# A change to a kernel

A Trainium2 kernel in raw Bass. Each change is traced through the code before it is run; then its result is given, and at the end why.

## The inputs

From the reference program:

~~~python
kernel_name = 'mk_rec_standalone_d1_rec_r8_160dc5'
~~~

The reference program's inputs, by name, type and shape:

~~~text
r_items: int32 [512, 50]
r_inputs: int32 [512, 50]
r_alias_inputs: int32 [512, 50]
L0_rec_item_features: float32 [12501, 128]
L0_rec_adj_row: int32 [150000]
L0_rec_adj_col: int32 [150000]
L0_rec_adj_val: float32 [150000]
L0_rec_emb: float32 [12501, 128]
L0_rec_w_1: float32 [256, 128]
L0_rec_w_2: float32 [128, 1]
L0_rec_glu1_w: float32 [128, 128]
L0_rec_glu1_b: float32 [128]
L0_rec_glu2_w: float32 [128, 128]
~~~

## The kernel

This version passes the check below. Parts that the changes do not touch are left out, as marked.

~~~python
from contextlib import ExitStack
import concourse.bass as bass
from concourse import mybir
ALU = mybir.AluOpType
ACT = mybir.ActivationFunctionType
AX_X = mybir.AxisListType.X
F32 = mybir.dt.float32
BF16 = mybir.dt.bfloat16
I32 = mybir.dt.int32
U8 = mybir.dt.uint8
P = 128
W_K = 12.0
EPS = 1e-12
LAYERS = 2
def ge(eng, sem, value):
    if isinstance(value, int) and value <= 0:
        return
    eng.wait_ge(sem, value)
def recommender_program(nc, items, inputs, alias, features, adj_row, adj_col, adj_val, emb,
                        w_1, w_2, glu1_w, glu1_b, glu2_w, out):
    B, L = items.shape
    N, D = emb.shape
    E = adj_row.shape[0]
    BT = B // P
    BUCKET = 256
    NB = -(-N // BUCKET)
    ROWS = NB * BUCKET
    COLS = E // P
    TAIL = E - COLS * P
    C = 8
    SG = 8
    GR = -(-(COLS + 1) // (C * SG))
    R = 4
    NK = -(-(SG * C * P + NB * (R - 1)) // (R * P))
    LC = NK * R
    Q = 4
    ECOLS = (GR * SG + Q) * C
    T = 24
    NT = -(-((E + GR * NB * (R - 1) + NB * (P - 1)) // P) // T) * T
    NST = NT // T
    FAR = float(2 ** 20)
    SR, PR = 8, 4
    assert NST % 2 == 0 and SG % Q == 0 and D == P and 0 < TAIL < P and T % SR == 0 and SR % PR == 0
    LOOP = 2 * min(NST // 2 - 1, L // 2, NB // 2)
    LG = 4
    NG = -(-L // LG)
    NR = 4
    NS = -(-N // 512)
    REM = N - (NS - 1) * 512
    assert 2 * NG >= NS
    TP = 32
    TC = [T * (NST * n // 3) for n in range(4)]
    FITS = "a tile's bucket id counts the buckets that begin at or before it, less one: 0 to NB - 1"
    assert T % 4 == 0 and T <= TP and max(TC[n + 1] - TC[n] for n in range(3)) <= 512 and NB <= 64
    with ExitStack() as ctx:
        def sb(name, shape, dt=F32):
            return ctx.enter_context(nc.sbuf_tensor(name, shape, dt))
        def sem(name):
            return ctx.enter_context(nc.semaphore(name))
        slots = nc.dram_tensor("sorted_edges", [NT * P // R, 2 * R], F32).ap()
        table1 = nc.dram_tensor("table1", [ROWS, D], F32).ap()
        combined = nc.dram_tensor("combined", [ROWS, D], F32).ap()
        acc = sb("acc", [P, ROWS])
        big = sb("big", [P, ROWS])
        ring = sb("ring", [P, 2 * L * D])
        at = [0]
        def carve(base, words, dt=F32):
            v = base[:, at[0]:at[0] + words]
            at[0] += words
            return v if dt == F32 else v.bitcast(dt)
        e_row = carve(big, ECOLS, I32)
        e_col = carve(big, ECOLS, I32)
        bkt_i = carve(big, ECOLS, I32)
        col_f = carve(big, ECOLS)
        e_val = carve(big, ECOLS)
        bkt = carve(big, ECOLS // 2, BF16)
        code = carve(big, ECOLS)
        at_c = big[:, 0:Q * C * 2 * LC].rearrange("p (h t w n) -> p h t w n", h=Q, t=C, w=2)
        assert Q * C * 2 * LC <= 4 * ECOLS
        block_at = carve(big, NK * P)
        iota_c = carve(big, LC * C // 2, BF16).rearrange("p (c t) -> p c t", t=C)
        hot_c = carve(big, Q * LC * C // 2, BF16).rearrange("p (h c t) -> p h c t", h=Q, t=C)
        assert at[0] <= ROWS
        at[0] = 0
        tile_iota = carve(ring, NT)
        tile_ge = carve(ring, NT // 2, BF16)
        oh1 = ring[:, at[0]:at[0] + Q * NB * C // 2].bitcast(BF16).rearrange("p (h b t) -> p h b t", h=Q, t=C)
        at_p = carve(ring, Q * C * P).rearrange("p (h t n) -> p h t n", h=Q, t=C)
        begun = carve(ring, NK * P)
        gofs = carve(ring, GR * NB).rearrange("p (g b) -> p g b", g=GR)
        delta = carve(ring, GR * (NB + 1)).rearrange("p (g b) -> p g b", g=GR)
        dstep = carve(ring, GR * (NB + 1)).rearrange("p (g b) -> p g b", g=GR)
        rank = carve(ring, NB * C).rearrange("p (b t) -> p b t", t=C)
        assert at[0] <= 2 * L * D
        sorted_rows = big[:, 0:-(-NT // P) * 2 * P].rearrange("p (m s w) -> p m s w", w=2, s=P)
        at[0] = 0
        m_lo = carve(ring, NT)
        m_val = carve(ring, NT)
        m_col = carve(ring, NT, I32)
        m_code = ring[:, at[0]:at[0] + NT].bitcast(I32)
        msg = carve(ring, 2 * T * D).rearrange("p (s d) -> p s d", d=D)
        onehot = carve(ring, SR * BUCKET).rearrange("p (s r) -> p s r", r=BUCKET)
        assert at[0] <= 2 * L * D
        at[0] = 0
        nh1 = carve(big, L * P)
        xT = carve(big, 2 * LG * P).rearrange("p (s n) -> p s n", s=2)
        ysum = carve(big, 2 * LG * P).rearrange("p (s n) -> p s n", s=2)
        nh2 = carve(big, 2 * LG * P).rearrange("p (s n) -> p s n", s=2)
        hsum = carve(big, 4 * D).rearrange("p (s d) -> p s d", s=4)
        hrow = carve(big, D)
        hsT = carve(big, P)
        bias2 = carve(big, P)
        beta = carve(big, L)
        sess = carve(big, 4 * D).rearrange("p (s d) -> p s d", s=4)
        selT = carve(big, P)
        junk = carve(big, D)
        rown = carve(big, 8)
        normed = carve(big, NR * 2 * D).rearrange("p (s q d) -> p s q d", s=NR, q=2)
        assert at[0] <= ROWS
        seq = ring[:, :].rearrange("p (h l d) -> p h l d", h=2, l=L)
        stage = sb("stage", [P, 4 * 512 * 2])
        ostage = stage[:, :].rearrange("p (s n) -> p s n", s=4)
        gnr = sb("gnr", [P, 2, 2, D])
# ... lines 124 to 130 left out
        gate = sb("gate", [P, 3])
        toti = sb("toti", [P, NB], I32)
        toti2 = sb("toti2", [P, NB], I32)
        sqj = sb("sqj", [P, 2, D])
        tot = sb("tot", [P, NB])
# ... lines 136 to 140 left out
        at[0] = 0
        counts = [carve(stage, GR * NB, dt).rearrange("p (g b) -> p g b", b=NB) for dt in (F32, I32, F32, F32)]
        gcnt, gpad_i, gpad, gcum = counts
        lstart = sb("lstart", [P, GR + 1, NB + 1])
# ... lines 145 to 147 left out
        block_id = sb("block_id", [P, NK])
        block_to = sb("block_to", [P, NK], I32)
        iota_p = sb("iota_p", [P, P], BF16)
        moved = sb("moved", [P, LC, 2])
        mlo = sb("mlo", [P, 2 * T])
        mval = sb("mval", [P, 2 * T])
        cring = sb("cring", [P, 2 * T], I32)
        startc = sb("startc", [P, 1])
        tile_id = sb("tile_id", [1, NST * TP], U8)
        base = sb("base", [P, 2, NB])
        oh = sb("oh", [P, 2, NB, C], BF16)
        posf = sb("posf", [P, C])
        posi = sb("posi", [P, C], I32)
        place_i = sb("place_i", [P, 3, C], I32)
        place_p = sb("place_p", [P, 2, C], BF16)
        place_c = sb("place_c", [P, 2, C], BF16)
        idle = sb("idle", [P, Q])
        it_i = sb("it_i", [P, BT, L], I32)
        al_i = sb("al_i", [P, BT, L], I32)
        in_i = sb("in_i", [P, BT, L], I32)
        it_f = sb("it_f", [P, BT, L])
        it_n = sb("it_n", [P, BT, L])
        al_f = sb("al_f", [P, BT, L])
        mask = sb("mask", [P, BT, L])
        maskn = sb("maskn", [P, BT, L])
        mcnt = sb("mcnt", [P, BT])
        mrec = sb("mrec", [P, BT])
        sidf = sb("sidf", [P, L, BT])
        sidi = sb("sidi", [P, L, BT], I32)
        junkl = sb("junkl", [P, BT, L])
        ssq = sb("ssq", [P, 2 * NB])
        ginv = sb("ginv", [P, 2 * NB])
        w1a = sb("w1a", [D, D])
        w1b = sb("w1b", [D, D])
        w2c = sb("w2c", [D, 1])
        g1 = sb("g1", [D, D])
        g2 = sb("g2", [D, D])
        g1T = sb("g1T", [D, D])
        g2T = sb("g2T", [D, D])
        b1c = sb("b1c", [D, 1])
        erow = sb("erow", [L, D])
        eT = sb("eT", [D, L])
        posb = sb("posb", [D, L])
        bank = [ctx.enter_context(nc.psum_tensor(f"bank{i}", [P, 512], F32)) for i in range(8)]
        def in_bank(bt, k, q):
            return bank[q + (2 * (k % 2) if bt == 0 else 0)]
        def octv(b):
            return bank[b][:, 0:NB * C].rearrange("p (b t) -> p b t", t=C)
        s_edge = sem("s_edge")
        s_sess = sem("s_sess")
        s_wts = sem("s_wts")
        s_cst = sem("s_cst")
        s_gate = sem("s_gate")
        s_init = sem("s_init")
        s_zero = sem("s_zero")
        s_v = sem("s_v")
        s_oh1 = sem("s_oh1")
        s_h = sem("s_h")
        s_red = sem("s_red")
        s_ls = sem("s_ls")
        s_lc = sem("s_lc")
        s_lcc = sem("s_lcc")
        s_tge = sem("s_tge")
        s_toff = sem("s_toff")
        s_oh = sem("s_oh")
        s_base = sem("s_base")
        s_rank = sem("s_rank")
        s_rel = sem("s_rel")
        s_hc = sem("s_hc")
        s_hp = sem("s_hp")
        s_val = sem("s_val")
        s_pm = sem("s_pm")
        s_bg = sem("s_bg")
        s_dst = sem("s_dst")
        s_to = sem("s_to")
        s_gev = sem("s_gev")
        s_sct = sem("s_sct")
        s_free = sem("s_free")
        s_mtr = sem("s_mtr")
        s_mtc = sem("s_mtc")
        s_mta = sem("s_mta")
        s_meta = sem("s_meta")
        s_mr = sem("s_mr")
        s_mrdy = sem("s_mrdy")
        s_g = [sem(f"s_g{u}") for u in range(2 * T)]
        s_S = sem("s_S")
        s_mm = sem("s_mm")
        s_acc = sem("s_acc")
        s_t1 = sem("s_t1")
        s_t1a = sem("s_t1a")
        s_t1v = sem("s_t1v")
        s_t1w = sem("s_t1w")
        s_eld = sem("s_eld")
        s_fld = sem("s_fld")
        s_fz = sem("s_fz")
        s_ec = sem("s_ec")
        s_eT = sem("s_eT")
        s_ea = sem("s_ea")
        s_t2 = sem("s_t2")
        s_g2r = sem("s_g2r")
        s_ssq = sem("s_ssq")
        s_cmb = sem("s_cmb")
        s_cw = sem("s_cw")
        s_wT = sem("s_wT")
        s_wTc = sem("s_wTc")
        s_pos = sem("s_pos")
        s_posc = sem("s_posc")
        s_sqv = sem("s_sqv")
        s_nrm = sem("s_nrm")
        s_gi = sem("s_gi")
        s_gn = sem("s_gn")
        s_gnT = sem("s_gnT")
        s_gnc = sem("s_gnc")
        s_sid = sem("s_sid")
        s_sq = s_g[0:2 * NG]
        s_x = sem("s_x")
        s_xc = sem("s_xc")
        s_hs = sem("s_hs")
        s_hT = sem("s_hT")
        s_z = sem("s_z")
        s_th = sem("s_th")
        s_hsc = sem("s_hsc")
        s_p2 = sem("s_p2")
        s_b2 = sem("s_b2")
        s_y = sem("s_y")
        s_ya = sem("s_ya")
        s_sg = sem("s_sg")
        s_bt = sem("s_bt")
        s_bm = sem("s_bm")
        s_ss = sem("s_ss")
        s_sn = sem("s_sn")
        s_sT = sem("s_sT")
        s_sTc = sem("s_sTc")
        s_sc = sem("s_sc")
        s_sca = sem("s_sca")
        s_scv = sem("s_scv")
        s_out = [sem(f"s_out{i}") for i in range(4)]
        block = ctx.enter_context(nc.Block())
        GRP = 7
        assert NB % GRP == 0
        emb_full = N // P
        emb_rest = N - emb_full * P
        tab = [t.rearrange("(g p) d -> p g d", p=P) for t in (table1, combined)]
        big_rows = big[:, :].rearrange("p (g d) -> p g d", d=D)
        acc_rows = acc[:, :].rearrange("p (g d) -> p g d", d=D)
        ring_rows = ring[:, 0:ROWS].rearrange("p (g d) -> p g d", d=D)
        @block.sync
        def _(sp):
            sp.wait_ge(s_init, 3)
            for n, (dst, src) in enumerate(((e_row, adj_row), (e_col, adj_col), (e_val, adj_val))):
                sp.dma_start(dst[:, 0:COLS], src[0:COLS * P].rearrange("(p t) -> p t", t=COLS)).then_inc(s_edge, 16)
                sp.dma_start(dst[0:TAIL, COLS:COLS + 1],
                             src[COLS * P:E].rearrange("(p t) -> p t", t=1)).then_inc(s_edge, 16)
            sp.wait_ge(s_cst, 1)
            sp.dma_start(slots.rearrange("(p x) w -> p (x w)", p=P), acc[:, 0:NT * 2]).then_inc(s_zero, 16)
            sp.wait_ge(s_free, GR + 2)
            lines = slots.rearrange("(j x) w -> j (x w)", x=P // R)
            full = NT // P
            sp.dma_start(big[:, 0:full * 2 * P].rearrange("p (m w) -> p m w", m=full),
                         lines[0:full * P, :].rearrange("(m p) w -> p m w", p=P)).then_inc(s_meta, 16)
            sp.dma_start(big[0:NT - full * P, full * 2 * P:(full + 1) * 2 * P], lines[full * P:NT, :]
                         ).then_inc(s_meta, 16)
            for r in range(NB // GRP):
                sp.wait_ge(s_t1a, (GRP * (r + 1) + 1) // 2)
                sp.wait_ge(s_t1v, (GRP * (r + 1)) // 2)
                a, b = 2 * GRP * r, 2 * GRP * (r + 1)
                sp.dma_start(tab[0][:, a:b, :], big_rows[:, a:b, :]).then_inc(s_t1w, 16)
            sp.wait_ge(s_t1w, 16 * (NB // GRP))
            sp.dma_start(big_rows[:, 0:emb_full, :],
                         emb[0:emb_full * P, :].rearrange("(g p) d -> p g d", p=P)).then_inc(s_eld, 16)
            sp.wait_ge(s_fz, 1)
            sp.dma_start(big_rows[0:emb_rest, emb_full, :], emb[emb_full * P:N, :]).then_inc(s_eld, 16)
            sp.wait_ge(s_ec, NB)
            sp.dma_start(big_rows[0:emb_rest, emb_full, :], features[emb_full * P:N, :]).then_inc(s_fld, 16)
            sp.dma_start(big_rows[:, 0:emb_full, :],
                         features[0:emb_full * P, :].rearrange("(g p) d -> p g d", p=P)).then_inc(s_fld, 16)
            for r in range(NB // GRP):
                sp.wait_ge(s_cmb, GRP * (r + 1))
                a, b = 2 * GRP * r, 2 * GRP * (r + 1)
                sp.dma_start(tab[1][:, a:b, :], ring_rows[:, a:b, :]).then_inc(s_cw, 16)
            for bt in range(BT):
                for q in range(-(-NS // 2)):
                    m = (-(-NS // 2)) * bt + q
                    sp.wait_ge(s_sca, m + 1)
                    if 2 * q + 1 < NS:
                        sp.wait_ge(s_scv, (NS // 2) * bt + q + 1)
                    a, b = 1024 * q, min(1024 * q + 1024, N)
                    sp.dma_start(out[bt * P:(bt + 1) * P, a:b], ostage[:, m % 4, 0:b - a]).then_inc(s_out[m % 4], 16)
            total = (-(-NS // 2)) * BT
            for i in range(4):
                sp.wait_ge(s_out[i], 16 * ((total - i + 3) // 4))
        @block.gpsimd
        def _(pool):
            pool.memset(acc[:, :], 0.0).then_inc(s_cst, 1)
            pool.memset(gate[:, :], 0.0).then_inc(s_gate, 1)
            pool.memset(ones[:, :], 1.0).then_inc(s_cst, 1)
            pool.memset(ident[:, :], 0.0).then_inc(s_cst, 1)
            pool.memset(onesb[:, :], 1.0).then_inc(s_cst, 1)
            pool.iota(iota_r[:, :], [[1, BUCKET]], base=0, channel_multiplier=0,
                      allow_small_or_imprecise_dtypes=True).then_inc(s_cst, 1)
            pool.iota(iota_bc[:, :, :], [[1, NB], [0, C]], base=0, channel_multiplier=0,
                      allow_small_or_imprecise_dtypes=True).then_inc(s_cst, 1)
            pool.iota(iota_l[:, :], [[1, L]], base=0, channel_multiplier=0,
                      allow_small_or_imprecise_dtypes=True).then_inc(s_cst, 1)
            pool.iota(tile_iota[:, :], [[1, NT]], base=0, channel_multiplier=0,
                      allow_small_or_imprecise_dtypes=True).then_inc(s_cst, 1)
            pool.iota(iota_p[:, :], [[R, P]], base=0, channel_multiplier=0,
                      allow_small_or_imprecise_dtypes=True).then_inc(s_cst, 1)
            pool.iota(iota_c[:, :, :], [[1, LC], [0, C]], base=0, channel_multiplier=0,
                      allow_small_or_imprecise_dtypes=True).then_inc(s_cst, 1)
            pool.iota(block_at[:, :], [[R, NK * P]], base=0, channel_multiplier=0,
                      allow_small_or_imprecise_dtypes=True).then_inc(s_cst, 1)
            pool.iota(block_id[:, :], [[P, NK]], base=0, channel_multiplier=1,
                      allow_small_or_imprecise_dtypes=True).then_inc(s_cst, 1)
            pool.wait_ge(s_cst, 12)
            pool.affine_select(out=ident[:, :], in_=ident[:, :], compare_op=ALU.not_equal, fill=1.0, base=0,
                               pattern=[[-1, P]], channel_multiplier=1).then_inc(s_cst, 1)
            pool.affine_select(out=lower[:, :], in_=onesb[:, :], compare_op=ALU.is_gt, fill=0.0, base=0,
                               pattern=[[1, P]], channel_multiplier=-1).then_inc(s_cst, 1)
            def opened(n, waits):
                pool.wait_ge(s_gate, n + 1)
                for s, v in waits:
                    ge(pool, s, v)
                pool.tensor_tensor(gate[:, 0:1], gate[:, 1:2], gate[:, 1:2], ALU.add).then_inc(s_gate, 1)
            pool.sem_inc(s_free, 2)
            pool.wait_ge(s_zero, 16)
            with pool.Fori(0, GR) as g:
                opened(g, [(s_gev, g + 2), (s_to, g + 1)])
                for k in range(NK):
                    pool.indirect_dma_start(slots, bass.IndirectOffsetOnAxis(block_to[:, k:k + 1], 0),
                                            moved[:, k * R:(k + 1) * R, :].rearrange("p r w -> p (r w)"), None,
                                            bounds_check=NT * P // R - 1, oob_is_err=False).then_inc(s_sct, 16)
# ... lines 380 to 382 left out
            def gather_step(layer, source, c, h):
                opened(GR + NST * layer + c, [(s_mr, NST * layer + c + 1)])
                for u in range(T):
                    s = h * T + u
                    pool.indirect_dma_start(msg[:, s, :], None, source,
                                            bass.IndirectOffsetOnAxis(cring[:, s:s + 1], 0)).then_inc(s_g[s], 16)
            for layer, source in enumerate((emb, table1)):
                if layer:
                    pool.wait_ge(s_t1w, 16 * (NB // GRP))
                for c in range(2):
                    gather_step(layer, source, c, c)
                with pool.Fori(1, NST // 2) as i:
                    for h in range(2):
                        gather_step(layer, source, 2 * i + h, h)
            pool.wait_ge(s_cw, 16 * (NB // GRP))
            pool.wait_ge(s_sid, 1)
            for bt in range(BT):
# ... lines 400 to 402 left out
                for l in range(L):
                    pool.indirect_dma_start(seq[:, half, l, :], None, combined,
                                            bass.IndirectOffsetOnAxis(sidi[:, l, bt:bt + 1], 0)
                                            ).then_inc(s_sq[half * NG + l // LG], 16)
        @block.scalar
        def _(act):
# ... lines 409 to 423 left out
            def evacuate():
                act.copy(moved[:, :, :].rearrange("p c w -> p w c"),
                         bank[4][:, 0:2 * LC].rearrange("p (w c) -> p w c", w=2)).then_inc(s_gev, 1)
            act.wait_ge(s_init, 5)
            with act.Fori(0, GR) as g:
                for s in range(SG):
# ... lines 430 to 433 left out
                    for t in range(C):
# ... lines 435 to 438 left out
                        for q, what in enumerate((code, e_val)):
                            last = act.activation(at_c[:, r, t, q, :], hot_c[:, r, :, t], ACT.Copy,
                                                  scale=what[:, bass.ds(n * C + t, 1)])
                        last.then_inc(s_val, 1)
            act.wait_ge(s_pm, SG * GR + 4)
# ... lines 444 to 449 left out
            def fetch(layer, c, h):
                ge(act, s_mm, NT * layer + T * (c - 1))
                act.copy(mlo[:, h * T:(h + 1) * T], m_lo[:, bass.ds(c * T, T)])
                act.copy(mval[:, h * T:(h + 1) * T], m_val[:, bass.ds(c * T, T)])
                act.copy(cring[:, h * T:(h + 1) * T], m_col[:, bass.ds(c * T, T)]).then_inc(s_mr, 1)
            act.wait_ge(s_mrdy, 1)
            act.wait_ge(s_mta, -(-NT // P))
            for c in range(2):
                fetch(0, c, c)
            with act.Fori(1, NST // 2) as i:
                for h in range(2):
                    fetch(0, 2 * i + h, h)
# ... lines 462 to 467 left out
            def emb_rows(c, h):
                act.wait_ge(s_eT, c + 1)
                act.copy(idle[:, h:h + 1], ones[:, 0:1])
                act.copy(gnr[:, h, :, :], big_rows[:, bass.ds(2 * c, 2), :]).then_inc(s_ec, 1)
            with act.Fori(0, LOOP // 2) as i:
                for h in range(2):
                    emb_rows(2 * i + h, h)
                    fetch(1, 2 * i + h + 2, h)
            for c in range(LOOP, max(NB, NST - 2)):
                if c < NB:
                    emb_rows(c, c % 2)
                if c + 2 < NST:
                    fetch(1, c + 2, c % 2)
            for g in range(NB):
                act.wait_ge(s_t2, g + 1)
                act.copy(acc[:, 2 * D * g:2 * D * (g + 1)], bank[5 + g % 2][:, 0:2 * D]).then_inc(s_g2r, 1)
            act.wait_ge(s_g2r, NB)
            for g in range(0, NB, 2):
                for q in range(2):
                    ge(act, s_ssq, g + q - 1)
                    act.activation(sqj[:, q, :], acc[:, (2 * g + q) * D:(2 * g + q + 1) * D], ACT.Square,
                                   scale=1.0 / (LAYERS + 1), accum_out=ssq[:, 2 * g + q:2 * g + q + 1]
                                   ).then_inc(s_ssq, 1)
            act.wait_ge(s_ssq, 2 * ((NB + 1) // 2))
            act.wait_ge(s_sqv, 1)
            act.activation(ginv[:, :], ssq[:, :], ACT.Sqrt).then_inc(s_nrm, 1)
            act.wait_ge(s_gi, 3)
            for g in range(NB):
                ge(act, s_gnT, g - NR + 1)
                for q in range(2):
                    last = act.activation(normed[:, g % NR, q, :], acc[:, (2 * g + q) * D:(2 * g + q + 1) * D], ACT.Copy,
                                          scale=ginv2[:, 2 * g + q:2 * g + q + 1])
                last.then_inc(s_gn, 1)
            def tanh_step(bt, k):
                m, w = NG * bt + k, min(LG, L - LG * k)
                act.wait_ge(s_z, m + 1)
                ge(act, s_y, NG * (bt - 1) + k + 1)
                for j in range(w):
                    l = LG * k + j
                    last = act.activation(nh1[:, l * P:(l + 1) * P], in_bank(bt, k, 1)[:, j * P:(j + 1) * P],
                                          ACT.Tanh, bias=posb[:, L - 1 - l:L - l])
                last.then_inc(s_th, 1)
            def read_in(bt, k):
                if bt >= BT:
                    return
                m, w = NG * bt + k, min(LG, L - LG * k)
                if k < NG:
                    act.wait_ge(s_x, m + 1)
                    ge(act, s_z, m - 1)
                    act.copy(xT[:, m % 2, 0:w * P], in_bank(bt, k, 0)[:, 0:w * P]).then_inc(s_xc, 1)
                if k:
                    tanh_step(bt, k - 1)
            for k in range(NG + 1):
                read_in(0, k)
            for w in range(BT + 1):
                for k in range(NG):
                    if w < BT:
                        m, n = NG * w + k, min(LG, L - LG * k) * P
                        act.wait_ge(s_ya, m + 1)
                        ge(act, s_bt, m - 1)
                        act.activation(nh2[:, m % 2, 0:n], ysum[:, m % 2, 0:n], ACT.Sigmoid).then_inc(s_sg, 1)
                    read_in(w + 1, k)
                    if w and 2 * k < NS:
                        m = (-(-NS // 2)) * (w - 1) + k
                        n = 512 if 2 * k < NS - 1 else REM
                        act.wait_ge(s_sc, NS * (w - 1) + 2 * k + 1)
                        ge(act, s_out[m % 4], 16 * (m // 4))
                        act.copy(ostage[:, m % 4, 0:n], bank[5][:, 0:n]).then_inc(s_sca, 1)
                read_in(w + 1, NG)
                if w < BT:
                    act.wait_ge(s_sn, 5 * w + 1)
                    act.activation(rown[:, 1:2], rown[:, 0:1], ACT.Sqrt).then_inc(s_sn, 1)
        @block.vector
        def _(dve):
            dve.memset(e_row[:, COLS:ECOLS], -1).then_inc(s_init, 1)
            dve.memset(e_col[:, COLS:ECOLS], 0).then_inc(s_init, 1)
            dve.memset(e_val[:, COLS:ECOLS], 0.0).then_inc(s_init, 1)
            dve.memset(lstart[:, GR, :], 0.0).then_inc(s_init, 1)
            dve.memset(place_p[:, 1, :], 0.0)
            dve.memset(at_p[:, 2, :, :], 0.0)
            dve.memset(place_c[:, 1, :], 0.0).then_inc(s_init, 1)
            chain = [0]
            def link(ins):
                chain[0] += 1
                ins.then_inc(s_v, 1)
                dve.wait_ge(s_v, chain[0])
            dve.wait_ge(s_edge, 96)
            dve.wait_ge(s_init, 5)
            link(dve.tensor_single_scalar(bkt_i, e_row, BUCKET.bit_length() - 1, ALU.arith_shift_right))
            link(dve.tensor_copy(bkt, bkt_i))
            dve.sem_inc(s_red, 1)
            dve.wait_ge(s_cst, 14)
            def count_step(n, q):
                dve.wait_ge(s_h, n + 1)
                dve.tensor_tensor(oh1[:, q, :, :], iota_bc[:, :, :],
                                  bkt[:, bass.ds(n * C, C)].unsqueeze(1).broadcast_to([P, NB, C]),
                                  ALU.is_equal).then_inc(s_oh1, 1)
            for q in range(Q):
                count_step(q, q)
            with dve.Fori(0, GR) as g:
                for s in range(SG):
                    count_step(SG * g + s + Q, s % Q)
                dve.wait_ge(s_h, SG * (g + 1) + Q)
                dve.tensor_copy(gcnt[:, bass.ds(g, 1), :], bank[4][:, 0:NB].unsqueeze(1)).then_inc(s_red, 1)
            dve.wait_ge(s_red, GR + 1)
            link(dve.tensor_scalar(gpad_i[:, :, :], gcnt[:, :, :], float(R - 1), None, ALU.add))
            link(dve.tensor_single_scalar(gpad_i[:, :, :], gpad_i[:, :, :], -R, ALU.bitwise_and))
            link(dve.tensor_copy(gpad[:, :, :], gpad_i[:, :, :]))
            for g in range(GR):
                last = dve.tensor_tensor_scan(gcum[:, g, :], ones[:, 0:NB], gpad[:, g, :], 0.0, ALU.mult, ALU.add)
            link(last)
            dve.tensor_copy(lstart[:, 0:GR, NB:NB + 1], gcum[:, :, NB - 1:NB])
            link(dve.tensor_tensor(lstart[:, 0:GR, 0:NB], gcum[:, :, :], gpad[:, :, :], ALU.subtract))
            link(dve.tensor_reduce(tot[:, :], gpad[:, :, :].rearrange("p g b -> p b g"), AX_X, ALU.add))
            link(dve.tensor_scalar(toti[:, :], tot[:, :], float(P - 1), None, ALU.add))
            link(dve.tensor_single_scalar(toti2[:, :], toti[:, :], P.bit_length() - 1, ALU.arith_shift_right))
            link(dve.tensor_copy(ntile[:, :], toti2[:, :]))
            link(dve.tensor_tensor_scan(cum[:, :], ones[:, 0:NB], ntile[:, :], 0.0, ALU.mult, ALU.add))
            link(dve.tensor_tensor(start[:, :], cum[:, :], ntile[:, :], ALU.subtract))
            link(dve.tensor_scalar(gofs[:, 0, :], start[:, :], float(P), None, ALU.mult))
            for g in range(1, GR):
                link(dve.tensor_tensor(gofs[:, g, :], gofs[:, g - 1, :], gpad[:, g - 1, :], ALU.add))
            dve.memset(delta[:, :, NB:NB + 1], FAR)
            link(dve.tensor_tensor(delta[:, :, 0:NB], gofs[:, :, :], lstart[:, 0:GR, 0:NB], ALU.subtract))
            link(dve.tensor_scalar(delta[:, :, :], delta[:, :, :], 1.0 / R, None, ALU.mult))
            dve.tensor_copy(dstep[:, :, 0:1], delta[:, :, 0:1])
            dve.tensor_tensor(dstep[:, :, 1:NB + 1], delta[:, :, 1:NB + 1], delta[:, :, 0:NB], ALU.subtract).then_inc(s_ls, 1)
            link(dve.tensor_tensor_reduce(picked[0:NB, :], start[0:NB, :], ident[0:NB, 0:NB], 1.0, 0.0,
                                          ALU.mult, ALU.add, startc[0:NB, :]))
            dve.tensor_scalar(tile_ge[0:NB, :], tile_iota[0:NB, :], startc[0:NB, 0:1], None, ALU.is_ge).then_inc(s_tge, 1)
            dve.wait_ge(s_lc, 1)
            dve.tensor_copy(lscol[:, :], bank[5][0:NB + 1, 0:GR])
            dve.tensor_copy(dscol[:, :], bank[5][0:NB + 1, GR:2 * GR]).then_inc(s_lcc, 1)
            dve.wait_ge(s_tge, 2)
            ids = tile_id[:, :].rearrange("o (c w) -> o c w", w=TP)
            for n in range(3):
                a, b = TC[n], TC[n + 1]
                dve.tensor_scalar(ids[:, a // T:b // T, 0:T],
                                  bank[5 + n][0:1, 0:b - a].rearrange("o (c w) -> o c w", w=T), -1.0, None,
                                  ALU.add).then_inc(s_toff, 1)
            link(dve.tensor_single_scalar(bkt_i, e_row, BUCKET - 1, ALU.bitwise_and))
            link(dve.tensor_scalar(col_f, e_col, 0.0, float(N - 1), ALU.max, ALU.min))
# ... lines 610 to 612 left out
            def build(n, h):
                dve.tensor_tensor(oh[:, h, :, :], iota_bc[:, :, :],
                                  bkt[:, bass.ds(n * C, C)].unsqueeze(1).broadcast_to([P, NB, C]),
                                  ALU.is_equal).then_inc(s_oh, 1)
            def hot_columns(n, r):
                dve.wait_ge(s_val, C * n + 1)
                dve.tensor_tensor(hot_c[:, r, :, :], iota_c[:, :, :],
                                  place_c[:, r % 2, :].unsqueeze(1).broadcast_to([P, LC, C]), ALU.is_equal).then_inc(s_hc, 1)
            def hot_partitions(n, r, part):
                t = slice(part * C // 2, (part + 1) * C // 2)
                if part == 0:
                    dve.wait_ge(s_pm, n + 1)
                dve.tensor_tensor(at_p[:, r, t, :], iota_p[:, :].unsqueeze(1).broadcast_to([P, C // 2, P]),
                                  place_p[:, r % 2, t].unsqueeze(2).broadcast_to([P, C // 2, P]),
                                  ALU.is_equal).then_inc(s_hp, 1)
            def sort_step(g, s, v):
# ... lines 629 to 632 left out
                else:
                    dve.tensor_copy(base[:, 1 - h, :], lstart[:, bass.ds(g + 1, 1), 0:NB].rearrange("p o b -> p (o b)")
                                    ).then_inc(s_base, 1)
                dve.tensor_tensor(rank[:, :, :], octv(h), oh[:, h, :, :], ALU.mult).then_inc(s_rel, 1)
# ... lines 637 to 653 left out
            def targets(g, part):
                if part == 0:
                    dve.tensor_copy(dsnow[:, :], dscol[:, bass.ds(g, 1)])
                    dve.tensor_scalar(begun[0:NB + 1, :], block_at[0:NB + 1, :], lscol[:, bass.ds(g, 1)], None,
                                      ALU.is_ge).then_inc(s_bg, 1)
                else:
                    dve.wait_ge(s_dst, g + 1)
                    dve.wait_ge(s_free, g + 2)
                    dve.tensor_tensor(block_to[:, :], bank[7][:, 0:NK], block_id[:, :], ALU.add).then_inc(s_to, 1)
            v0 = chain[0]
            dve.wait_ge(s_lcc, 1)
            dve.sem_inc(s_rel, 2)
            dve.tensor_copy(base[:, 0, :], lstart[:, 0, 0:NB]).then_inc(s_base, 1)
            build(0, 0)
            build(1, 1)
            dve.sem_inc(s_val, Q * C + 1)
            dve.sem_inc(s_hp, 2)
            with dve.Fori(0, GR) as g:
                for s in range(SG):
                    sort_step(g, s, v0 + 4 * (SG * g + s))
                    if s == 1:
                        targets(g, 0)
                    if s == SG - 1:
                        targets(g, 1)
            chain[0] = v0 + 4 * SG * GR
            dve.wait_ge(s_v, chain[0])
            hot_columns(SG * GR, Q - 1)
            hot_partitions(SG * GR, Q - 1, 0)
            hot_partitions(SG * GR, Q - 1, 1)
            for m in range(-(-NT // P)):
                w = min(P, NT - P * m)
                dve.wait_ge(s_mtr, m + 1)
                dve.tensor_copy(m_code[:, m * P:m * P + w], bank[m % 2][:, 0:w]).then_inc(s_mtc, 1)
            dve.wait_ge(s_mtc, -(-NT // P))
            dve.tensor_single_scalar(m_col, m_code, BUCKET.bit_length() - 1, ALU.arith_shift_right)
            link(dve.tensor_single_scalar(m_code, m_code, BUCKET - 1, ALU.bitwise_and))
            dve.tensor_copy(m_lo, m_code).then_inc(s_mrdy, 1)
            def one_hot(u):
                dve.tensor_scalar(onehot[:, u % SR, :], iota_r[:, :], mlo[:, u:u + 1], mval[:, u:u + 1],
                                  ALU.is_equal, ALU.mult).then_inc(s_S, 1)
            def session_inputs():
                dve.wait_ge(s_sess, 48)
                dve.tensor_copy(al_f[:, :, :], al_i[:, :, :])
                link(dve.tensor_copy(it_f[:, :, :], it_i[:, :, :]))
                link(dve.tensor_scalar(it_n[:, :, :], it_f[:, :, :], 0.0, float(N), ALU.is_lt, ALU.mult))
                link(dve.tensor_tensor(it_f[:, :, :], it_f[:, :, :], it_n[:, :, :], ALU.add))
                link(dve.tensor_scalar(it_n[:, :, :], it_f[:, :, :], 0.0, float(N - 1), ALU.max, ALU.min))
                link(dve.tensor_scalar(mask[:, :, :], in_i[:, :, :], 0.0, None, ALU.not_equal))
                link(dve.tensor_reduce(mcnt[:, :], mask[:, :, :], AX_X, ALU.add))
                link(dve.reciprocal(mrec[:, :], mcnt[:, :]))
                for bt in range(BT):
                    link(dve.tensor_scalar(maskn[:, bt, :], mask[:, bt, :], mrec[:, bt:bt + 1], None, ALU.mult))
            def session_rows(l, v):
                dve.wait_ge(s_v, v + l)
                for bt in range(BT):
                    last = dve.scalar_tensor_tensor(junkl[:, bt, :], iota_l[:, :], al_f[:, bt, bass.ds(l, 1)],
                                                    it_n[:, bt, :], ALU.is_equal, ALU.mult,
                                                    accum_out=sidf[:, bass.ds(l, 1), bt])
                last.then_inc(s_v, 1)
            def add_embeddings(c, h):
                dve.wait_ge(s_eT, c + 3)
                dve.wait_ge(s_acc, NT + T * (c + 1) + 1)
                dve.tensor_tensor(acc[:, bass.ds(2 * D * c, 2 * D)], acc[:, bass.ds(2 * D * c, 2 * D)],
                                  bank[5 + h][:, 0:2 * D], ALU.add).then_inc(s_ea, 1)
            def round_step(layer, c, h, last=False):
                _, word = nc.values_load_multi_w_load_instructions(
                    tile_id[:, :].bitcast(I32)[:, bass.ds(c * (TP // 4), T // 4)], engines=[mybir.EngineType.DVE],
                    min_val=0, max_val=0x3F3F3F3F, skip_runtime_bounds_check_because=FITS)
                for u in range(T):
                    j = NT * layer + T * c + u
                    dve.wait_ge(s_mm, j + 1)
                    if not last or u + SR < T:
                        if u + SR == T:
                            dve.wait_ge(s_mr, NST * layer + c + 2)
                        one_hot((h * T + u + SR) % (2 * T))
                    off = nc.s_assert_within(((word[u // 4] >> (8 * (u % 4))) & 63) * BUCKET, 0, ROWS - BUCKET,
                                             skip_runtime_bounds_check_because=FITS)
                    dve.wait_ge(s_acc, j + 1)
                    if layer and u == 0:
                        dve.wait_ge(s_ea, c + 2 if not isinstance(c, int) else min(c, NB) + 2)
                    dve.tensor_tensor(acc[:, bass.ds(off, BUCKET)], acc[:, bass.ds(off, BUCKET)],
                                      bank[u % PR][:, 0:BUCKET], ALU.add).then_inc(s_acc, 1)
                if layer == 0 and not (isinstance(c, int) and c >= L):
                    session_rows(c, v1)
                if layer == 1 and not (isinstance(c, int) and c >= NB):
                    add_embeddings(c, h)
            dve.sem_inc(s_acc, 1)
            dve.wait_ge(s_zero, 16)
            for layer in range(LAYERS):
                dve.wait_ge(s_mr, NST * layer + 1)
                for u in range(SR):
                    one_hot(u)
                if layer == 0:
                    session_inputs()
                    v1 = chain[0]
                else:
                    dve.sem_inc(s_ea, 2)
                with dve.Fori(0, LOOP // 2) as i:
                    for h in range(2):
                        round_step(layer, 2 * i + h, h)
                for c in range(LOOP, NST):
                    round_step(layer, c, c % 2, last=(c == NST - 1))
                if layer == 0:
                    chain[0] += L
                    dve.wait_ge(s_v, chain[0])
                    dve.tensor_copy(sidi[:, :, :], sidf[:, :, :]).then_inc(s_sid, 1)
                    for g in range(1, NB, 2):
                        dve.wait_ge(s_t1, g + 1)
                        dve.tensor_copy(big[:, 2 * D * g:2 * D * (g + 1)], bank[6][:, 0:2 * D]).then_inc(s_t1v, 1)
                    dve.wait_ge(s_t1w, 16 * (NB // GRP))
                    dve.memset(big_rows[:, emb_full, :], 0.0).then_inc(s_fz, 1)
            dve.wait_ge(s_fld, 32)
            dve.wait_ge(s_mm, LAYERS * NT)
            for g in range(NB):
                cols = slice(2 * D * g, 2 * D * (g + 1))
                dve.wait_ge(s_g2r, g + 1)
                dve.scalar_tensor_tensor(ring[:, cols], acc[:, cols], 1.0 / (LAYERS + 1), big[:, cols],
                                         ALU.mult, ALU.add).then_inc(s_cmb, 1)
            v2 = chain[0]
            dve.wait_ge(s_cmb, NB)
            for n in range(2 * (NB // 2)):
                g = 2 * (n // 2) + 1
                cols = slice((2 * g + n % 2) * D, (2 * g + n % 2 + 1) * D)
                ge(dve, s_v, v2 + n - 3)
                last = dve.tensor_tensor_reduce(hsum[:, n % 4, :], acc[:, cols], acc[:, cols],
                                                1.0 / (LAYERS + 1) ** 2, 0.0, ALU.mult, ALU.add,
                                                ssq[:, 2 * g + n % 2:2 * g + n % 2 + 1]).then_inc(s_v, 1)
                chain[0] += 1
            dve.wait_ge(s_v, chain[0])
            dve.sem_inc(s_sqv, 1)
            dve.wait_ge(s_nrm, 1)
            dve.tensor_scalar(ginv[:, :], ginv[:, :], EPS, None, ALU.max).then_inc(s_gi, 1)
            dve.wait_ge(s_gi, 1)
            dve.reciprocal(ginv[:, :], ginv[:, :]).then_inc(s_gi, 1)
            dve.wait_ge(s_gi, 2)
            dve.tensor_scalar(ginv2[:, :], ginv[:, :], 1.0 / (LAYERS + 1), None, ALU.mult).then_inc(s_gi, 1)
            for g in range(NB):
                dve.wait_ge(s_gnT, g + 1)
                dve.tensor_copy(acc[:, 2 * D * g:2 * D * (g + 1)], bank[5 + g % 2][:, 0:2 * D]).then_inc(s_gnc, 1)
            dve.wait_ge(s_cw, 16 * (NB // GRP))
            def read_in(bt, k):
                if bt >= BT or k == NG:
                    return
                dve.wait_ge(s_sq[bt % 2 * NG + k], 16 * (NST + min(LG, L - LG * k) * (bt // 2 + 1)))
                dve.wait_ge(s_v, chain[0])
                for l in range(LG * k, min(L, LG * k + LG)):
                    if l >= 2:
                        dve.wait_ge(s_v, h_at[l - 2])
                        last = dve.scalar_tensor_tensor(hsum[:, l % 4, :], seq[:, bt % 2, l, :],
                                                        maskn[:, bt, l:l + 1], hsum[:, (l - 2) % 4, :],
# ... lines 804 to 875 left out
        def _(pe):
# ... lines 877 to 904 left out
            last.then_inc(s_tge, 1)
            pe.wait_ge(s_toff, 3)
            def rank_step(n, h):
                pe.wait_ge(s_oh, n + 1)
# ... lines 909 to 919 left out
            def permute(n, s):
                r = (s - 2) % Q
                for t in range(C):
                    if t % (C // 2) == 0:
                        pe.wait_ge(s_hp, 2 * n + t // (C // 2) + 1)
                    pe.wait_ge(s_val, C * (n + 2) + t + 2)
                    last = pe.matmul(bank[4][:, 0:2 * LC], at_p[:, r, t, :],
                                     at_c[:, r, t, :, :].rearrange("p w c -> p (w c)"),
                                     start=(s == 2 and t == 0), stop=(s == 1 and t == C - 1),
                                     skip_group_check=True)
                last.then_inc(s_pm, 1)
# ... lines 931 to 959 left out
            def transpose_embeddings(c, h):
                pe.wait_ge(s_ec, c + 1)
                pe.wait_ge(s_ea, c + 1)
                for q in range(2):
                    last = pe.transpose(bank[5 + h][:, q * D:(q + 1) * D], gnr[:, h, q, :], ident[:, :])
                last.then_inc(s_eT, 1)
            def products(layer, c, it, h):
                for u in range(T):
                    j = NT * layer + T * c + u
                    pe.wait_ge(s_g[h * T + u], 16 * ((NST // 2) * layer + it + 1))
                    pe.wait_ge(s_S, j + 1)
                    ge(pe, s_acc, j + 2 - PR)
                    pe.matmul(bank[u % PR][:, 0:BUCKET], msg[:, h * T + u, :], onehot[:, u % SR, :],
                              start=True, stop=True).then_inc(s_mm, 1)
            for layer in range(LAYERS):
# ... lines 975 to 980 left out
                with pe.Fori(1, LOOP // 2) as i:
                    for h in range(2):
                        products(layer, 2 * i + h, i, h)
                        if layer == 1:
                            transpose_embeddings(2 * i + h, h)
                for c in range(LOOP, NST):
                    products(layer, c, c // 2, c % 2)
                    if layer == 1 and c < NB:
# ... lines 989 to 1008 left out
            def first_product(bt, k):
                m, w = NG * bt + k, min(LG, L - LG * k)
                pe.wait_ge(s_xc, m + 1)
                ge(pe, s_th, m if bt else m - 1)
                pe.matmul(in_bank(bt, k, 1)[:, 0:w * P], w1b[:, :], xT[:, m % 2, 0:w * P], start=True, stop=True).then_inc(s_z, 1)
            def rows_in(bt, k):
                if bt >= BT:
                    return
                m, w = NG * bt + k, min(LG, L - LG * k)
                pe.wait_ge(s_sq[bt % 2 * NG + k], 16 * (NST + w * (bt // 2 + 1)))
                ge(pe, s_xc, m if bt else m - 1)
                for j in range(w):
                    last = pe.transpose(in_bank(bt, k, 0)[:, j * P:(j + 1) * P], seq[:, bt % 2, LG * k + j, :], ident[:, :])
                last.then_inc(s_x, 1)
            def read_out(bt, k):
                m, w = NG * bt + k, min(LG, L - LG * k)
                pe.wait_ge(s_sg, m + 1)
                ge(pe, s_bm, m - 1)
                for j in range(w):
                    last = pe.matmul(bank[(4, 7)[m % 2]][:, j:j + 1], nh2[:, m % 2, j * P:(j + 1) * P], w2c[:, :],
                                     start=True, stop=True)
                last.then_inc(s_bt, 1)
            def scores(bt, n):
                if bt < 0 or n >= NS:
                    return
                w = 512 if n < NS - 1 else REM
                if n % 2:
                    ge(pe, s_scv, (NS // 2) * bt + n // 2)
                else:
                    ge(pe, s_sca, (-(-NS // 2)) * bt + n // 2)
                pe.matmul(bank[5 + n % 2][:, 0:w], selT[:, :], acc[:, 512 * n:512 * n + w],
                          start=True, stop=True).then_inc(s_sc, 1)
# ... lines 1041 to 1079 left out
_INS = ["r_items", "r_inputs", "r_alias_inputs", "L0_rec_item_features", "L0_rec_adj_row", "L0_rec_adj_col",
        "L0_rec_adj_val", "L0_rec_emb", "L0_rec_w_1", "L0_rec_w_2", "L0_rec_glu1_w", "L0_rec_glu1_b", "L0_rec_glu2_w"]
def kernel(**inputs):
    import numpy as _np
    import concourse.bacc as _bacc
    from concourse import mybir as _mybir
    from concourse.bass_utils import run_bass_kernel_spmd as _run
    nc = _bacc.Bacc("TRN2", target_bir_lowering=False, num_devices=1)
    arrays, args = {}, []
    for name in _INS:
        a = _np.ascontiguousarray(inputs[name])
        arrays[f"in_{name}"] = a
        args.append(nc.dram_tensor(f"in_{name}", a.shape, _mybir.dt.from_np(a.dtype), kind="ExternalInput").ap())
    shape = (inputs["r_items"].shape[0], inputs["L0_rec_emb"].shape[0])
    args.append(nc.dram_tensor("scores", shape, _mybir.dt.float32, kind="ExternalOutput").ap())
# ... lines 1095 to 1098 left out
~~~

## The check

Each version is built for the chip and then run in the instruction-level simulator with its race detector on. The run must end, and the outputs must be finite and agree with the reference within bounds. A version can fail by a data race, a semaphore race, a deadlock, NaN or inf, wrong values, a read of memory that it has not written, or a refusal by the build. The simulator fills memory that was never written with NaN and refuses most reads of bytes that still belong to an earlier tile. The race detector takes semaphore waits and drains, with what follows from them, as order. Queue order serves between TensorE's matmuls and transposes, except in the row-tile case below; on another engine it does not order a compute instruction's write after an earlier compute instruction's read, whatever the distance. It also counts as data races, when nothing orders them, two engines on one PSUM bank and 32-partition quadrant, reads included; two matmuls from different row tiles of one tiling mode into one bank and quadrant; and two Pool instructions in which different Q7 cores both read or both write the same 16 partitions, the cores being counted from each operand's start partition. A wait on an engine's compute instruction covers its earlier compute instructions. Most reads of SBUF or PSUM bytes last written under another tensor's name are refused, padding included.

## Change 1, to the kernel above

~~~diff
--- before.py
+++ after.py
@@ -59,6 +59,7 @@
             return ctx.enter_context(nc.semaphore(name))
         slots = nc.dram_tensor("sorted_edges", [NT * P // R, 2 * R], F32).ap()
         table1 = nc.dram_tensor("table1", [ROWS, D], F32).ap()
+        tile_words = nc.dram_tensor("tile_words", [1, NST * TP], U8).ap()
         combined = nc.dram_tensor("combined", [ROWS, D], F32).ap()
         acc = sb("acc", [P, ROWS])
         big = sb("big", [P, ROWS])
@@ -209,6 +210,7 @@
         s_lcc = sem("s_lcc")
         s_tge = sem("s_tge")
         s_toff = sem("s_toff")
+        s_tow = sem("s_tow")
         s_oh = sem("s_oh")
         s_base = sem("s_base")
         s_rank = sem("s_rank")
@@ -300,6 +302,8 @@
                              src[COLS * P:E].rearrange("(p t) -> p t", t=1)).then_inc(s_edge, 16)
             sp.wait_ge(s_cst, 1)
             sp.dma_start(slots.rearrange("(p x) w -> p (x w)", p=P), acc[:, 0:NT * 2]).then_inc(s_zero, 16)
+            sp.wait_ge(s_toff, 3)
+            sp.dma_start(tile_words, tile_id[:, :]).then_inc(s_tow, 16)
             sp.wait_ge(s_free, GR + 2)
             lines = slots.rearrange("(j x) w -> j (x w)", x=P // R)
             full = NT // P
@@ -717,7 +721,7 @@
                                   bank[5 + h][:, 0:2 * D], ALU.add).then_inc(s_ea, 1)
             def round_step(layer, c, h, last=False):
                 _, word = nc.values_load_multi_w_load_instructions(
-                    tile_id[:, :].bitcast(I32)[:, bass.ds(c * (TP // 4), T // 4)], engines=[mybir.EngineType.DVE],
+                    tile_words.bitcast(I32)[:, bass.ds(c * (TP // 4), T // 4)], engines=[mybir.EngineType.DVE],
                     min_val=0, max_val=0x3F3F3F3F, skip_runtime_bounds_check_because=FITS)
                 for u in range(T):
                     j = NT * layer + T * c + u
@@ -739,6 +743,7 @@
                     add_embeddings(c, h)
             dve.sem_inc(s_acc, 1)
             dve.wait_ge(s_zero, 16)
+            dve.wait_ge(s_tow, 16)
             for layer in range(LAYERS):
                 dve.wait_ge(s_mr, NST * layer + 1)
                 for u in range(SR):
~~~

### Trace

1. The diff in order.
 - Hunk 1 adds a DRAM tensor `tile_words`, `[1, NST * TP]`, U8.
 - Hunk 2 adds semaphore `s_tow`.
 - Hunk 3 adds on SP, after the zero-fill DMA of `slots`, `sp.wait_ge(s_toff, 3)` and a DMA from `tile_id[:, :]` to `tile_words`.
 - Hunk 4 moves the register loads of `round_step` from SBUF `tile_id` to `tile_words`.
 - Hunk 5 adds `dve.wait_ge(s_tow, 16)` before the layer loop.

2. Does the new SP wait close a cycle? `s_toff` reaches 3 from the three DVE instructions `dve.tensor_scalar(ids[:, a // T:b // T, 0:T], ...).then_inc(s_toff, 1)`. They need `s_edge` at 96, `s_cst`, `s_lc` and `s_tge` at 2. SP issued the six edge DMAs (6 x 16 = 96) and the zero-fill before the new wait. Nothing that SP issues later feeds the count, rank or tile-id stages. The next SP wait is `s_free` at GR + 2, met only after the sort, which is later than the tile ids. No cycle shows in the printed lines.

3. Does DVE's `s_tow` wait stall? It stands after the whole sort and after `dve.wait_ge(s_zero, 16)`. The DMA was issued long before, so the count comes to 16 without help from the layer loop. The metadata DMA follows on SP without waiting for `s_tow`, and that is harmless because it touches `slots` and `big`.

4. Semaphore arithmetic. `s_tow` has one DMA raising it by 16 and one wait for 16, so only the full count passes; the Trainium skill's DMA page says the full 16 means that all data landed. `s_toff` now has two waiters, PE and SP, each for 3, with no clear. Three increments come from one in-order engine, so value 3 covers all three writes.

5. Data order. DVE's writes of `tile_id` precede SP's read through `s_toff`. No printed line rewrites `tile_id` afterwards, so there is no write after the read. The DRAM write precedes the register loads through `s_tow`. No race arises here.

6. Addresses of the loads. For c = 0 the slice is words 0 to 5; for c = 1, words 8 to 13; for c = NST - 1, words 8(NST - 1) to 8(NST - 1) + 5, the last being inside 8 NST words. One row of NST * 32 bytes bitcasts to NST * 8 words evenly. The layout in DRAM equals that in SBUF, so the values would be the same ids. A DRAM source for the register load has no limit stated by the Trainium skill; it does not say.

7. Which bytes does the new DMA read? `sp.dma_start(tile_words, tile_id[:, :])` covers all NST * TP bytes, 32 for each round. Who writes those bytes? `ids` is `tile_id` viewed as `o (c w)` with w = 32, and the writes take `0:T`, that is bytes 0 to 23. With n = 0, 1, 2 the ranges `a // T:b // T` cover all rounds from 0 to NST - 1. So for round 0, bytes 24 to 31 get no write; for round 1, bytes 56 to 63; for the last, the final 8 bytes.

8. Is there another writer of the padding? `tile_id` has its own `sb("tile_id", [1, NST * TP], U8)`, not a view of `big`, `ring` or `stage`. The opening DVE memsets name `e_row`, `e_col`, `e_val`, `lstart`, `place_p`, `at_p` and `place_c`; the printed Pool memsets name `acc`, `gate`, `ones`, `ident` and `onesb`. None names `tile_id`. The left-out parts of `kernel`, `rank_step`, `read_in`, `sort_step` and `weigh` cannot be judged.

9. Did the earlier version read the padding? Its load took `T // 4` = 6 of every 8 words, bytes 0 to 23 exactly, so it never did. The new loads likewise skip it in DRAM, which leaves the values right; the fault lies in the copy, which reads 8 unwritten bytes per round. U8 cannot hold a NaN, so only a check of written bytes would catch it; the check lists such a read as a failure.

10. Weighing. Order, counts and addresses hold. The read of `tile_id` padding happens on every schedule, as soon as the SP DMA runs, before any output exists. The forecast is a refusal for reading never-written memory, with some doubt whether a plain byte copy is policed.

Verdict before the run: it reads memory that it has not written, or goes out of bounds (chance of passing: 30 in 100).

### Result

The version read memory that it had not written, or went out of bounds.

~~~text
RuntimeError: Attempt to read data for sbuf tensor tile_id (id: 40) accessed memory that's partially uninitialized
~~~

## Trying a fix

Step 7 found it. The message's tensor `tile_id` is the source of the new SP copy, and "partially uninitialized" is bytes 24 to 31 of each 32-byte round, outside `0:T`. The copy must name only written bytes; the register loads need no others.

~~~diff
--- before.py
+++ after.py
@@ -304,5 +304,6 @@
             sp.dma_start(slots.rearrange("(p x) w -> p (x w)", p=P), acc[:, 0:NT * 2]).then_inc(s_zero, 16)
             sp.wait_ge(s_toff, 3)
-            sp.dma_start(tile_words, tile_id[:, :]).then_inc(s_tow, 16)
+            sp.dma_start(tile_words.rearrange("o (c w) -> o c w", w=TP)[:, :, 0:T],
+                         tile_id[:, :].rearrange("o (c w) -> o c w", w=TP)[:, :, 0:T]).then_inc(s_tow, 16)
             sp.wait_ge(s_free, GR + 2)
             lines = slots.rearrange("(j x) w -> j (x w)", x=P // R)
~~~

Both sides now cover bytes 0 to 23 of each round, which `s_toff` at 3 shows written. The loads take words 8c to 8c + 5, the same bytes in `tile_words`, so its unwritten padding stays unread. Counts and waits are unchanged: one DMA, `s_tow` at 16. The risk is a second fault hidden behind the first, most likely in the register load from DRAM, which the failed run may not have reached. Chance of passing: 84 in 100.

The patched version passed the check.

The run confirms that a copy of `0:T` of each round suffices, and that the register load from `tile_words`, the forecast's named risk, is accepted; the patched version was not run on a chip. The patch cures the fault and adds no order. It gives up only the single contiguous run, since the copy now moves NST runs of 24 bytes. Another place to mend is `tile_id` itself, by filling its padding in a DVE instruction ahead of the last one that raises `s_toff`, so that SP's wait for 3 covers it.

## Why change 1 failed

The rule is the check's refusal of unwritten bytes: the SBUF source of a plain DMA copy such as this one must name only bytes that have been written before the read, even where no later reader uses the copies of the others. Before the change the load's `T // 4` words of each `TP // 4` kept the padding out of every read. On a chip the copied padding would be arbitrary, but the loads from `tile_words` skip those words too, so by the code no value would change; not run on a chip.

The trace in hindsight. The forecast was right. Step 7 decided it by setting the extent of the DMA against that of the writes; step 9 rightly showed that the former load never touched the padding. Step 8 could not see the left-out parts, and the message now confirms that nothing there fills all of the padding before the read. Step 10's doubt, whether a plain byte copy is policed, is settled: it is. Step 6 left open whether a register load may take a DRAM source; the patched version keeps that load, so the build and simulator accept it. No second fault showed.

To carry over. When a change copies a whole buffer that earlier readers took in slices, compare the copy's extent with the union of the writes, since padding between rows may have no writer.
